# A change to a kernel

A Trainium2 kernel in raw Bass. Each change is traced through the code before it is run; then its result is given, and at the end why.

## The inputs

The reference program's inputs, by name, type and shape:

~~~text
x: float32 [32, 56, 128]
ctx_1024: float32 [32, 1500, 128]
L0_attn_Wq: float32 [128, 128]
L0_attn_Wk: float32 [128, 128]
L0_attn_Wv: float32 [128, 128]
L0_attn_Wa: float32 [128, 16]
L0_attn_Wg: float32 [128, 128]
L0_attn_Wo: float32 [128, 128]
L0_attn_A_log: float32 [16]
L0_attn_dt_bias: float32 [16]
L0_attn_rms_w: float32 [8]
L0_xattn_Wq: float32 [128, 128]
L0_xattn_bq: float32 [128]
L0_xattn_Wk: float32 [128, 128]
L0_xattn_bk: float32 [128]
L0_xattn_Wv: float32 [128, 128]
L0_xattn_bv: float32 [128]
L0_ffn_Wr: float32 [8, 128]
L0_ffn_Wg: float32 [8, 512, 128]
L0_ffn_Wu: float32 [8, 512, 128]
L0_ffn_Wd: float32 [8, 128, 512]
L1_attn_wq: float32 [128, 128]
L1_attn_wk: float32 [128, 128]
L1_attn_wv: float32 [128, 128]
L1_attn_wo: float32 [128, 128]
L1_xattn_Wq: float32 [128, 128]
L1_xattn_bq: float32 [128]
L1_xattn_Wk: float32 [128, 128]
L1_xattn_bk: float32 [128]
L1_xattn_Wv: float32 [128, 128]
L1_xattn_bv: float32 [128]
L1_xattn_Wo: float32 [128, 128]
L1_xattn_bo: float32 [128]
L1_ffn_router_w: float32 [128, 8]
L1_ffn_w1: float32 [8, 128, 512]
L1_ffn_b1: float32 [8, 512]
L1_ffn_w2: float32 [8, 512, 128]
L1_ffn_b2: float32 [8, 128]
L1_ffn_sw1: float32 [128, 512]
L1_ffn_sb1: float32 [512]
L1_ffn_sw2: float32 [512, 128]
L1_ffn_sb2: float32 [128]
~~~

## The kernel

This version passes the check below. Parts that the changes do not touch are left out, as marked.

~~~python
from contextlib import ExitStack
import numpy as np
import concourse.bass as bass
from concourse import mybir
F32 = mybir.dt.float32
F32R = mybir.dt.float32r
ALU = mybir.AluOpType
ACT = mybir.ActivationFunctionType
AX_X = mybir.AxisListType.X
B, L, D = 32, 56, 128
NT = B * L
S = 1500
H, DH = 16, 8
G, HG = 4, 4
CH = 4
CW = NT // CH
PAIRS = B // 2
ST, SW = 12, S // 12
SB = 500
# ... lines 20 to 65 left out
    return np.concatenate(parts, axis=1), at
def spread(ap, axis, n):
    ap = ap.unsqueeze(axis)
    shape = list(ap.shape)
    shape[axis] = n
    return ap.broadcast_to(shape)
def chunk(t, c):
    return t[:, c * CW:(c + 1) * CW]
class Flow:
    CREDIT = 2
    def __init__(self, sem, per=1):
        self.sem, self.per = sem, per
    def inc(self, instruction):
        instruction.then_inc(self.sem, 1)
    def wait(self, engine, slot, k=None):
        k = self.per if k is None else k
        engine.wait_ge(self.sem, slot * self.per + (self.CREDIT * self.per + k))
def give(engine, *flows):
    for f in flows:
        engine.sem_inc(f.sem, f.CREDIT * f.per)
def rolled(engine, n, slot, lag=None, slot2=None):
# ... lines 87 to 110 left out
class Shared:
    def semaphore(self, name):
        self.semaphores.append(self.nc.alloc_semaphore(name=name))
        return self.semaphores[-1]
def normalize(g, tag):
    nc = g.nc
    with ExitStack() as ctx:
        sem = lambda n: g.semaphore(f"{tag}_{n}")
        sq = ctx.enter_context(nc.sbuf_tensor(f"{tag}_sq", [128, NT], F32))
        sd = ctx.enter_context(nc.sbuf_tensor(f"{tag}_sd", [128, NT], F32))
        centred, squared, var_done, logged, rooted, normed = (
# ... lines 122 to 153 left out
def setup(g):
    nc = g.nc
    with ExitStack() as ctx:
        stream_in, filled = g.semaphore("stream_in"), g.semaphore("filled")
# ... lines 158 to 189 left out
def retention(g):
    nc, c_ = g.nc, g.c
    with ExitStack() as ctx:
        sem = lambda n: g.semaphore(f"ret_{n}")
        sb = lambda n, s, t=F32: ctx.enter_context(nc.sbuf_tensor(f"ret_{n}", s, t))
        qt = sb("qt", [128, NT])
        xk = sb("xk", [128, 2, NT])
        ot = sb("ot", [128, NT])
# ... lines 198 to 201 left out
        projected, squared, summed, rooted, scaled, copied = (
# ... lines 203 to 284 left out
        part = [sb(f"part{u}", [128, 2, 2 * L]) for u in range(2)]
        qb = [sb(f"qb{u}", [128, 2, H, L]) for u in range(2)]
        dm = [sb(f"dm{u}", [128, H, L]) for u in range(2)]
        vs = [sb(f"vs{u}", [128, D]) for u in range(2)]
# ... lines 289 to 292 left out
        parted, spreadq, dmade, v_out, v_copied, d_out, exped, masked, scored, weighed, pved, own, reduced = (
# ... lines 294 to 304 left out
                            t = nc.gpsimd.tensor_tensor(qb[u][:, k], spread(q, 1, H), spread(c_["head_of"], 2, L), ALU.mult)
# ... lines 306 to 321 left out
                            mm = nc.tensor.matmul(g.ps[:, 2 + k, 0:CW], c_["after"], dm[u][:, 8 * k:8 * k + 8, :], start=True, stop=True)
# ... lines 323 to 422 left out
def project_back(g, tag, weight, source, bias=None):
    nc = g.nc
    with ExitStack() as ctx:
        projected, added = (g.semaphore(f"{tag}_{n}") for n in ("projected", "added"))
# ... lines 427 to 442 left out
def context_attention(g):
    nc, c_ = g.nc, g.c
    scale = 1.0 / float(np.float32(D) ** 0.5)
    with ExitStack() as ctx:
        sem = lambda n: g.semaphore(f"ctx_{n}")
        flow = lambda n, per=1: Flow(sem(n), per)
        sb = lambda n, s, t=F32: ctx.enter_context(nc.sbuf_tensor(f"ctx_{n}", s, t))
        qq = sb("qq", [128, 2, NT])
        zt = sb("zt", [128, NT])
        q_out, q_done, k_out, k_done = sem("q_out"), sem("q_done"), sem("k_out"), sem("k_done")
# ... lines 453 to 473 left out
        ct = [sb(f"ct{k}", [128, 3, SB]) for k in range(2)]
        part = [sb(f"part{u}", [128, 2, 2 * L]) for u in range(2)]
# ... lines 476 to 479 left out
        loaded = [sem(f"loaded{w}") for w in range(4)]
        parted, turned, c_copied, scored, peaked, exped, inverted, p_turned, p_copied, pved, divided, z_turned, z_copied = (
            flow(n, k) for n, k in (("parted", 1), ("turned", 6), ("c_copied", 6), ("scored", 1), ("peaked", 3), ("exped", 1),
                                    ("inverted", 1), ("p_turned", 3), ("p_copied", 3), ("pved", 1), ("divided", 1), ("z_turned", 1), ("z_copied", 1)))
        SUMS, TURN = slice(0, 128), slice(128, 256)
        with nc.Block() as block:
# ... lines 486 to 496 left out
            def _(pe):
# ... lines 498 to 509 left out
                def weigh(p, w):
                    z_copied.wait(pe, p - 1)
                    for n in range(3):
                        p_copied.wait(pe, p, n + 1)
                        for t in range(4 * n, 4 * n + 4):
                            for k in range(2):
                                mm = nc.tensor.matmul(g.bank(7)[64 * k:64 * k + L, SUMS], pt[:, t, 64 * k:64 * k + L], cx[w][k][:, t, :],
                                                      start=(t == 0), stop=(t == ST - 1), skip_group_check=True)
                    pved.inc(mm)
# ... lines 519 to 553 left out
            def _(act):
                give(act, c_copied, exped)
                def exponentials(p, u):
# ... lines 557 to 559 left out
                    exped.inc(nc.scalar.activation(pr[u][:].rearrange("p (n s) -> p n s", n=3), g.ps[:, 4:7, 0:SB], ACT.Exp,
                                                   bias=small[:, u, 2:3], scale=scale, accum_out=small[:, u, 3:4]))
# ... lines 562 to 571 left out
            def _(dve):
# ... lines 573 to 592 left out
                def peaks(p, u):
                    scored.wait(dve, p)
                    exped.wait(dve, p - 2)
                    c = g.bank(6)[:, SB + 4:SB + 5]
                    peaked.inc(v.tensor_reduce(small[:, u, 0:1], g.ps[:, 4:7, 0:SB], mybir.AxisListType.XY, ALU.max))
                    peaked.wait(dve, p, 1)
                    peaked.inc(v.tensor_tensor(small[:, u, 1:2], small[:, u, 0:1], c, ALU.add))
                    peaked.wait(dve, p, 2)
                    peaked.inc(v.tensor_scalar(small[:, u, 2:3], c, small[:, u, 1:2], scale, ALU.subtract, ALU.mult))
# ... lines 602 to 619 left out
def choose(g, tag, router, capacity=None):
    nc, c_ = g.nc, g.c
    with ExitStack() as ctx:
        sem = lambda n: g.semaphore(f"{tag}_{n}")
        sb = lambda n: ctx.enter_context(nc.sbuf_tensor(f"{tag}_{n}", [128, TT, E], F32))
        sc, hot1, hot2, rest, tmp, w1, w2, pos1, pos2, scan = (sb(n) for n in ("sc", "hot1", "hot2", "rest", "tmp", "w1", "w2", "pos1", "pos2", "scan"))
        row = ctx.enter_context(nc.sbuf_tensor(f"{tag}_row", [128, 8, TT], F32))
        logits_out, centred, exped, stepped, counted, ready, weights_out, copied, kept = (
# ... lines 628 to 631 left out
        with nc.Block() as block:
# ... lines 633 to 648 left out
            def _(act):
                act.wait_ge(centred, 1)
                nc.scalar.activation(sc[:], tmp[:], ACT.Exp).then_inc(exped, 1)
                act.wait_ge(weights_out, 1)
                for k in range(4):
                    n = min(4, TT - 4 * k) * 128
                    nc.scalar.copy(g.ct[:, k * 512:k * 512 + n], g.bank(5 + k if k < 3 else 0)[0:E, 0:n]).then_inc(copied, 1)
                act.wait_ge(copied, 4)
            @block.sync
            def _(sp):
                sp.wait_ge(copied, 4)
                sp.dma_start(g.ct_dram, g.ct[:]).then_inc(kept, 16)
                sp.wait_ge(kept, 16)
            @block.vector
            def _(dve):
# ... lines 664 to 671 left out
                v.tensor_tensor(tmp[:], tiles(0), wide(0), ALU.subtract).then_inc(centred, 1)
                dve.wait_ge(exped, 1)
# ... lines 674 to 714 left out
                v.tensor_tensor(w1[:], w1[:], wide(5), ALU.mult).then_inc(ready, 1)
def experts_relu(g):
    nc, c_ = g.nc, g.c
    UN = CH * FT
    with ExitStack() as ctx:
        sem = lambda n: g.semaphore(f"ffn_{n}")
        flow = lambda n, per=1: Flow(sem(n), per)
        sb = lambda n, s, t=F32: ctx.enter_context(nc.sbuf_tensor(f"ffn_{n}", s, t))
# ... lines 723 to 727 left out
        loaded = [sem(f"loaded{u}") for u in range(2)]
        zeroed, added = sem("zeroed"), sem("added")
        scaled, up_out, rectified, hidden, down_out = (flow(n, k) for n, k in (
            ("scaled", CH), ("up_out", UN), ("rectified", UN), ("hidden", UN), ("down_out", UN)))
        with nc.Block() as block:
            @block.sync
            def _(sp):
                def slot(e, u, h):
                    down_out.wait(sp, e - 2)
                    sp.dma_start(wg[u][:], g.d["FWgT"][e]).then_inc(loaded[u], 16)
                    sp.dma_start(wu[u][:], g.d["FWuT"][e]).then_inc(loaded[u], 16)
                    sp.dma_start(wd[u][:].rearrange("p (f d) -> p f d", d=D), g.d["FWdT"][e].rearrange("(f p) d -> p f d", p=128)).then_inc(loaded[u], 16)
                    sp.dma_start(cb[u][:], spread(g.ct_dram[e], 0, 128)).then_inc(loaded[u], 16)
                rolled(sp, E, slot)
            @block.tensor
            def _(pe):
# ... lines 744 to 752 left out
                def slot(e, u, h):
                    for j in range(UN):
                        c, f = divmod(j, FT)
                        if j == 0:
                            pe.wait_ge(loaded[u], 64 * h + 64)
# ... lines 758 to 779 left out
            def _(dve):
                nc.vector.memset(zeros[:], 0.0).then_inc(zeroed, 1)
                give(dve, scaled, hidden)
                def slot(e, u, h):
                    dve.wait_ge(loaded[u], 64 * h + 64)
# ... lines 785 to 793 left out
                for c in range(CH):
                    nc.vector.tensor_tensor(chunk(g.xt, c), chunk(g.xt, c), g.bank(c)[:, 0:CW], ALU.add).then_inc(added, 1)
# ... lines 796 to 799 left out
def causal_attention(g):
    nc, c_ = g.nc, g.c
    scale = DH ** -0.5
    with ExitStack() as ctx:
        sem = lambda n: g.semaphore(f"rot_{n}")
        flow = lambda n, per=1: Flow(sem(n), per)
        sb = lambda n, s, t=F32: ctx.enter_context(nc.sbuf_tensor(f"rot_{n}", s, t))
        xq = sb("xq", [128, 2, NT])
        kt, ot = sb("kt", [128, NT]), sb("ot", [128, NT])
        turned = sb("turned", [128, 2, CW])
        qt = xq[:, 1, :]
        q_out, q_read, half, whole, copied = sem("q_out"), sem("q_read"), sem("half"), sem("whole"), sem("copied")
        sums_begun = sem("sums_begun")
        with nc.Block() as block:
            @block.tensor
            def _(pe):
                n = 0
                for c in range(CH):
                    for plain, swapped in (("RwqT", "RwqS"), ("RwkT", "RwkS")):
# ... lines 819 to 821 left out
                        nc.tensor.matmul(g.bank(2 * (n % 2) + 1)[:, 0:CW], g.w[swapped][:], chunk(g.xn, c), start=True, stop=True).then_inc(q_out, 1)
                        n += 1
            @block.scalar
            def _(act):
                nc.scalar.copy(xq[:, 0, :], g.xn[:]).then_inc(copied, 1)
                act.wait_ge(copied, 1)
            @block.vector
            def _(dve):
                n = 0
                for c in range(CH):
                    for to in (qt, kt[:]):
                        dve.wait_ge(q_out, n + 1)
# ... lines 834 to 836 left out
                        nc.vector.tensor_tensor(wide(turned[:, 1, :]), wide(g.bank(2 * (n % 2) + 1)[:, 0:CW]), by("sin"), ALU.mult).then_inc(half, 1)
                        dve.wait_ge(half, n + 1)
                        nc.vector.tensor_tensor(chunk(to, c), turned[:, 0, :], turned[:, 1, :], ALU.add).then_inc(whole, 1)
                        dve.wait_ge(whole, n + 1)
                        n += 1
        part = [sb(f"part{u}", [128, 2, 2 * L]) for u in range(2)]
# ... lines 843 to 845 left out
        vs = [sb(f"vs{u}", [128, 2, D]) for u in range(2)]
# ... lines 847 to 849 left out
        parted, spreadk, v_out, v_copied, scored, hidden, peaked, centred, exped, summed, divided, p_turned, p_copied, pved, own, reduced = (
# ... lines 851 to 853 left out
        padded = sem("padded")
        with nc.Block() as block:
            @block.gpsimd
            def _(pool):
                give(pool, spreadk, centred)
                def slot(p, u, h, scores, weights, sums):
                    if scores:
                        scored.wait(pool, p - 2)
# ... lines 862 to 865 left out
                    if weights:
                        peaked.wait(pool, p - 1)
# ... lines 868 to 871 left out
            def _(pe):
                give(pe, v_out, scored, p_turned, pved)
                def slot(p, u, h, scores, weights, sums):
# ... lines 875 to 891 left out
                    if scores:
                        v_copied.wait(pe, p - 1)
# ... lines 894 to 898 left out
                    if sums:
                        q = p - 2
                        p_copied.wait(pe, q)
                        v_copied.wait(pe, q)
                        own.wait(pe, q - 1)
# ... lines 904 to 914 left out
            def _(act):
                give(act, parted, v_copied, exped, p_copied)
                def slot(p, u, h, scores, weights, sums):
                    if scores:
                        scored.wait(act, p - 2)
                        v_out.wait(act, p - 2)
# ... lines 921 to 930 left out
                    if scores:
                        v_out.wait(act, p)
# ... lines 933 to 936 left out
            def _(dve):
# ... lines 938 to 941 left out
                def slot(p, u, h, scores, weights, sums):
                    if scores:
                        scored.wait(dve, p)
# ... lines 945 to 951 left out
                    if weights:
                        q, a = p - 1, ss[1 - u]
                        exped.wait(dve, q)
                        summed.inc(nc.vector.tensor_reduce(st[:, 1 - u, 1, :], a[:], AX_X, ALU.add))
                        summed.wait(dve, q, 1)
                        summed.inc(nc.vector.reciprocal(st[:, 1 - u, 2, :], st[:, 1 - u, 1, :]))
                        summed.wait(dve, q, 2)
                        p_turned.wait(dve, q - 2)
                        divided.inc(nc.vector.tensor_tensor(pp[1 - u][:, :, 0:L], a[:], spread(st[:, 1 - u, 2, :], 2, L), ALU.mult))
                    if sums:
# ... lines 962 to 964 left out
                        mask = c_["head_in_group"].rearrange("p (n v) -> p v n", v=2)
                        for k in range(2):
                            t = nc.vector.tensor_tensor(om[:, k], g.ps[:, 6:8, k * 2 * L:(k + 1) * 2 * L].rearrange("p v (n i) -> p v n i", i=L),
                                                        spread(mask, 3, L), ALU.mult)
                        own.inc(t)
                        own.wait(dve, q)
                        reduced.inc(nc.vector.tensor_reduce(ot[:, bass.ds(q * (2 * L), 2 * L)].rearrange("p (k i) -> p k i", k=2),
                                                            om[:].rearrange("p k v n i -> p k i (v n)"), AX_X, ALU.add))
                staged(dve, PAIRS, slot)
                reduced.wait(dve, PAIRS - 1)
        project_back(g, "roto", g.w["RwoT"][:], ot[:])
def head_attention(g):
    nc, c_ = g.nc, g.c
# ... lines 978 to 984 stand in the diff
        sb = lambda n, s, t=F32: ctx.enter_context(nc.sbuf_tensor(f"hat_{n}", s, t))
# ... lines 986 to 1023 stand in the diff
                        k_low.wait(sp, q)
                        scored.wait(sp, q - 2)
                        for n, part in enumerate((kh[1 - u], kl, kh[1 - u])):
                            for j in range(G):
                                sp.dma_start(k3[1 - u][32 * n:32 * n + 32, j, :].bitcast(F32), part[32 * j:32 * j + 32, :].bitcast(F32)).then_inc(placed[1 - u], 16)
# ... lines 1029 to 1049 stand in the diff
                        picked.wait(pe, q - 1)
                        v_copied.wait(pe, q)
                    for n, w in ((0, 3), (3, 1)):
# ... lines 1053 to 1124 stand in the diff
                for c in range(CH):
                    for n in range(2):
                        mm = nc.tensor.matmul(g.bank(c)[:, 0:CW], g.w[f"HWo{n}"][:], chunk(ot[:, n, :], c), start=(n == 0), stop=(n == 1))
                    mm.then_inc(projected, 1)
# ... lines 1129 to 1154 stand in the diff
                                    act.wait_ge(placed[u], 12 * 16 * h)
                            k_out.wait(act, p, n + 1)
                            k_high.inc(nc.scalar.activation(kh[u][:, n * SB:(n + 1) * SB], g.bank(MISC)[:, 0:SB], ACT.Identity, bias=g.w["Hbk"][:, 0:1]))
                            k_low.wait(act, p - 1, n + 1)
                            k_full.inc(nc.scalar.activation(kf[:, n * SB:(n + 1) * SB], g.bank(MISC)[:, 0:SB], ACT.Identity, bias=g.w["Hbk"][:, 0:1]))
# ... lines 1160 to 1183 stand in the diff
                            cols = slice(n * SB, (n + 1) * SB)
                            k_high.wait(pool, p, n + 1)
                            k_full.wait(pool, p, n + 1)
                            k_low.inc(nc.gpsimd.tensor_tensor(kl[:, cols], kf[:, cols], kh[u][:, cols].bitcast(F32), ALU.subtract))
                staged(pool, B, slot)
# ... lines 1189 to 1200 stand in the diff
                    own.inc(v.tensor_tensor(om[:], g.bank(PV)[:, 0:3 * L].rearrange("p (h i) -> p h i", h=3),
                                            spread(c_["head_of_three"], 2, L), ALU.mult))
                    own.wait(dve, q)
                    normed.wait(dve, q - 1)
# ... lines 1205 to 1261 stand in the diff
                normed.wait(dve, B - 1)
                for c in range(CH):
                    for n in range(2):
                        t = v.tensor_scalar(chunk(ot[:, n, :], c), chunk(ot[:, n, :], c), g.w["Hbv2"][:, n:n + 1], None, ALU.add)
                    t.then_inc(biased, 1)
                for c in range(CH):
                    dve.wait_ge(projected, c + 1)
                    x = chunk(g.xt, c)
                    v.scalar_tensor_tensor(out=x, in0=g.bank(c)[:, 0:CW], scalar=g.w["Hbo"][:, 0:1], in1=x, op0=ALU.add, op1=ALU.add).then_inc(added, 1)
                dve.wait_ge(added, CH)
def staged(engine, n, slot):
    slot(0, 0, 0, True, False, False)
    slot(1, 1, 0, True, True, False)
# ... lines 1275 to 1281 left out
def experts_silu(g):
    nc, c_ = g.nc, g.c
    UN = CH * FT
    N = E + 1
    with ExitStack() as ctx:
        sem = lambda n: g.semaphore(f"moe_{n}")
        flow = lambda n, per=1: Flow(sem(n), per)
        sb = lambda n, s, t=F32: ctx.enter_context(nc.sbuf_tensor(f"moe_{n}", s, t))
# ... lines 1290 to 1294 left out
        loaded = [sem(f"loaded{u}") for u in range(2)]
        tenthed, kept, weights_in, added = sem("tenthed"), sem("kept"), sem("weights_in"), sem("added")
        up_out, rectified, hidden, down_out = (flow(n, UN) for n in ("up_out", "rectified", "hidden", "down_out"))
        with nc.Block() as block:
            @block.sync
            def _(sp):
                sp.wait_ge(tenthed, 1)
                sp.dma_start(g.ct9_dram[E:N], tenth[:]).then_inc(kept, 16)
                sp.dma_start(g.ct9_dram[0:E], g.ct[:]).then_inc(kept, 16)
                sp.wait_ge(kept, 32)
                sp.dma_start(cts[:], g.ct9_dram).then_inc(weights_in, 16)
                def slot(e, u, h):
                    down_out.wait(sp, e - 2)
                    sp.dma_start(w1[u][:], g.d["Mw1"][e]).then_inc(loaded[u], 16)
                    sp.dma_start(w2[u][:].rearrange("p (f d) -> p f d", d=D), g.d["Mw2"][e].rearrange("(f p) d -> p f d", p=128)).then_inc(loaded[u], 16)
                    sp.dma_start(b1[u][:], g.d["Mb1"][e]).then_inc(loaded[u], 16)
                    sp.dma_start(cb[u][:], spread(g.ct9_dram[e], 0, 128)).then_inc(loaded[u], 16)
                rolled(sp, N, slot)
            @block.tensor
            def _(pe):
# ... lines 1315 to 1323 left out
                def slot(e, u, h):
                    for j in range(UN):
                        c, f = divmod(j, FT)
                        if j == 0:
                            pe.wait_ge(loaded[u], 64 * h + 64)
# ... lines 1329 to 1338 left out
            def _(act):
                give(act, rectified)
                def slot(e, u, h):
                    act.wait_ge(loaded[u], 64 * h + 64)
# ... lines 1343 to 1348 left out
            def _(dve):
                nc.vector.memset(tenth[:], 0.1).then_inc(tenthed, 1)
                give(dve, hidden)
                def slot(e, u, h):
                    dve.wait_ge(loaded[u], 64 * h + 64)
# ... lines 1354 to 1359 left out
                for c in range(CH):
                    nc.vector.tensor_tensor(chunk(g.xt, c), chunk(g.xt, c), g.bank(c)[:, 0:CW], ALU.add).then_inc(added, 1)
# ... lines 1362 to 1364 left out
    experts_silu(g)
def padded_heads(a):
    out = np.zeros((2, G, 32, a.shape[1]), a.dtype)
    by_head = a.reshape(G, HG, DH, a.shape[1])
    for i in range(3):
        out[0, :, 9 * i:9 * i + DH] = by_head[:, i]
    out[1, :, 0:DH] = by_head[:, 3]
    return out.reshape(2, 128, a.shape[1])
SMALL = {
    "Wq": ("L0_attn_Wq", lambda a: a), "Wk": ("L0_attn_Wk", lambda a: a), "Wv": ("L0_attn_Wv", lambda a: a),
    "Wa": ("L0_attn_Wa", lambda a: a), "Wg": ("L0_attn_Wg", lambda a: a), "Wo": ("L0_attn_Wo", lambda a: a),
    "A_log": ("L0_attn_A_log", lambda a: np.tile(a, (128, 1))), "dt_bias": ("L0_attn_dt_bias", lambda a: np.tile(a, (128, 1))),
    "FWrT": ("L0_ffn_Wr", lambda a: a.T), "Rrouter": ("L1_ffn_router_w", lambda a: a),
# ... lines 1378 to 1385 stand in the diff
    "HWo0": ("L1_xattn_Wo", lambda a: padded_heads(a.T)[0]), "HWo1": ("L1_xattn_Wo", lambda a: padded_heads(a.T)[1]),
    "Hbo": ("L1_xattn_bo", lambda a: a[:, None]),
    "XWq": ("L0_xattn_Wq", lambda a: a), "XWkT": ("L0_xattn_Wk", lambda a: a.T), "XWv": ("L0_xattn_Wv", lambda a: a),
    "Xbq": ("L0_xattn_bq", lambda a: a[:, None]), "Xbk": ("L0_xattn_bk", lambda a: a[:, None]), "Xbv": ("L0_xattn_bv", lambda a: a[:, None]),
    "rms_w": ("L0_attn_rms_w", lambda a: np.tile(a, H)[:, None]),
}
def layouts(inputs):
    x = {"xT": inputs["x"].reshape(NT, D).T, "consts": constants()[0], "ctx": inputs["ctx_1024"],
         "FWgT": inputs["L0_ffn_Wg"].transpose(0, 2, 1), "FWuT": inputs["L0_ffn_Wu"].transpose(0, 2, 1),
         "FWdT": inputs["L0_ffn_Wd"].transpose(0, 2, 1), "ctxT": inputs["ctx_1024"].transpose(0, 2, 1),
         "Mw1": np.concatenate([inputs["L1_ffn_w1"], inputs["L1_ffn_sw1"][None]]),
         "Mw2": np.concatenate([inputs["L1_ffn_w2"], inputs["L1_ffn_sw2"][None]]),
         "Mb1": np.concatenate([inputs["L1_ffn_b1"], inputs["L1_ffn_sb1"][None]]).reshape(E + 1, FT, 128).transpose(0, 2, 1),
# ... lines 1399 to 1402 left out
def decoder(nc, d, out, upto=99):
    g = Shared()
    g.nc, g.d, g.small = nc, d, list(SMALL) + ["Mb2"]
    with ExitStack() as ctx:
        g.semaphores = []
        sb = lambda n, s, t=F32: ctx.enter_context(nc.sbuf_tensor(n, s, t))
        g.xt, g.xn = sb("xt", [128, NT]), sb("xn", [128, NT])
# ... lines 1410 to 1414 left out
        g.ps = ctx.enter_context(nc.psum_tensor("banks", [128, 8, 512], F32))
        g.bank = lambda k: g.ps[:, k, :]
        g.ct = sb("ct", [E, NT])
# ... lines 1418 to 1446 left out
~~~

## The check

Each version is built for the chip and then run in the instruction-level simulator with its race detector on. The run must end, and the outputs must be finite and agree with the reference within bounds. A version can fail by a data race, a semaphore race, a deadlock, NaN or inf, wrong values, a read of memory that it has not written, or a refusal by the build. The simulator fills memory that was never written with NaN and refuses most reads of bytes that still belong to an earlier tile. The race detector takes semaphore waits and drains, with what follows from them, as order. Queue order serves between TensorE's matmuls and transposes, except in the row-tile case below; on another engine it does not order a compute instruction's write after an earlier compute instruction's read, whatever the distance. It also counts as data races, when nothing orders them, two engines on one PSUM bank and 32-partition quadrant, reads included; two matmuls from different row tiles of one tiling mode into one bank and quadrant; and two Pool instructions in which different Q7 cores both read or both write the same 16 partitions, the cores being counted from each operand's start partition. A wait on an engine's compute instruction covers its earlier compute instructions. Most reads of SBUF or PSUM bytes last written under another tensor's name are refused, padding included.

## Change 1, to the kernel above

~~~diff
--- before.py
+++ after.py
@@ -978,7 +978,11 @@
     scale = DH ** -0.5
     QW = HG * L
     V9 = DH + 1
-    PEAKS = 2 * G * 3
+    ROWS = H * L // 128
+    PEAKS = ROWS * 3
+    IT = ST // 2
+    AT = [5, 4, 4, 4, 4, 0]
+    BEFORE = [sum(AT[:i]) for i in range(IT)]
     with ExitStack() as ctx:
         sem = lambda n: g.semaphore(f"hat_{n}")
         flow = lambda n, per=1: Flow(sem(n), per)
@@ -986,38 +990,45 @@
         ct = [sb(f"ct{u}", [128, S]) for u in range(2)]
         kf, kl = sb("kf", [128, S]), sb("kl", [128, S], F32R)
         kh = [sb(f"kh{u}", [128, S], F32R) for u in range(2)]
-        qn = sb("qn", [128, L], F32R)
-        qm = [sb(f"qm{u}", [128, HG, L], F32R) for u in range(2)]
+        qm = [sb(f"qm{u}", [128, H, L], F32R) for u in range(2)]
         k3 = [sb(f"k3{u}", [128, G, S], F32R) for u in range(2)]
         q3 = [sb(f"q3{u}", [128, G, QW], F32R) for u in range(2)]
-        qf, qs = sb("qf", [96, G, L]), sb("qs", [96, G, L], F32R)
+        qs = sb("qs", [96, G, NT])
         vs = [sb(f"vs{u}", [SW, ST, H, V9]) for u in range(2)]
-        pb = [sb(f"pb{k}", [SW, H * L]) for k in range(3)]
-        tops, top = sb("tops", [128, 2 * G, 3]), sb("top", [128, 2 * G])
+        pb = [sb(f"pb{k}", [SW, H * L]) for k in range(4)]
+        tops, top = sb("tops", [128, ROWS, 3]), sb("top", [128, ROWS])
         om, on, rc = sb("om", [128, 3, L]), sb("on", [128, 2, L]), sb("rc", [128, 2, L])
         ot = sb("ot", [128, 2, NT])
         loaded, placed = ([sem(f"{n}{u}") for u in range(2)] for n in ("loaded", "placed"))
-        (n_out, n_copied, n_spread, k_full, v_out, v_copied, q_out, q_split, q_spread, peak_out, peaked, topped, top_out, shifted, k_out, k_high, k_low,
+        (qm_made, k_full, v_out, v_copied, q_spread, peak_out, peaked, topped, top_out, shifted, k_out, k_high, k_low,
          scored, exped, summed, own, picked, sum_out, inverted, normed) = (flow(n, k) for n, k in (
-            ("n_out", 1), ("n_copied", 1), ("n_spread", 1), ("k_full", 3),
-            ("v_out", 3), ("v_copied", 3), ("q_out", 1), ("q_split", 3), ("q_spread", 1), ("peak_out", PEAKS), ("peaked", PEAKS),
+            ("qm_made", 1), ("k_full", 3), ("v_out", 3), ("v_copied", 3), ("q_spread", 1), ("peak_out", PEAKS), ("peaked", PEAKS),
             ("topped", 1), ("top_out", 1), ("shifted", 1), ("k_out", 3), ("k_high", 3), ("k_low", 3),
             ("scored", ST), ("exped", ST), ("summed", ST), ("own", 1), ("picked", 2), ("sum_out", 1), ("inverted", 1), ("normed", 1)))
         projected, filled, added, biased = sem("projected"), sem("filled"), sem("added"), sem("biased")
+        q_out, q_full, q_high, q_low, q_in = (sem(n) for n in ("q_out", "q_full", "q_high", "q_low", "q_in"))
         MISC, PV, PK, LAST = 7, 6, 4, 5
-        NEXT, SUMS = G * L, G * L + L
-        V_AT, Q_AT, K_AT = 1, 5, 7
-        AT = [2, 3, 3, 3, 2, 1, 2, 3, 3, 2, 0, 0]
-        BEFORE = [sum(AT[:t]) for t in range(ST)]
-        peak_of = lambda m: (m % G, (m // G) % 2, m // (2 * G))
+        qh, ql = ot[:, 0, :].bitcast(F32R), ot[:, 1, :]
+        peak_of = lambda m: (m % ROWS, m // ROWS)
+        from_third = lambda p: not isinstance(p, int) or p >= 3
         with nc.Block() as block:
             @block.sync
             def _(sp):
+                def spread_queries():
+                    for n, part in enumerate((g.xn, g.xn, ql)):
+                        if n == 0:
+                            sp.wait_ge(q_full, CH)
+                        if n == 2:
+                            sp.wait_ge(q_low, CH)
+                        for j in range(G):
+                            sp.dma_start(qs[32 * n:32 * n + 32, j, :], part[32 * j:32 * j + 32, :]).then_inc(q_in, 16)
                 def slot(p, u, h, keys, maxima, sums):
                     if keys:
                         v_out.wait(sp, p - 2)
                         k_out.wait(sp, p - 2)
                         sp.dma_start(ct[u][:], g.d["ctxT"][p]).then_inc(loaded[u], 16)
+                    if isinstance(p, int) and p == 1:
+                        spread_queries()
                     if maxima:
                         q = p - 1
                         k_high.wait(sp, q)
@@ -1029,21 +1040,22 @@
                 staged(sp, B, slot)
             @block.tensor
             def _(pe):
-                give(pe, n_out, v_out, q_out, peak_out, top_out, k_out, scored, summed, sum_out)
-                pe.wait_ge(filled, 7)
+                give(pe, v_out, peak_out, top_out, k_out, scored, summed, sum_out)
+                for c in range(CH):
+                    nc.tensor.matmul(g.bank(c)[:, 0:CW], g.w["HWqT"][:], chunk(g.xn, c), start=True, stop=True).then_inc(q_out, 1)
                 def sum_weights(q):
                     picked.wait(pe, q)
-                    normed.wait(pe, q - 1)
-                    nc.tensor.matmul(g.bank(MISC)[:, SUMS:SUMS + L], c_["spread_sum"], on[:, 0, :], start=True, stop=True)
-                    sum_out.inc(nc.tensor.matmul(g.bank(MISC)[:, SUMS + L:SUMS + 2 * L], c_["spread_sum4"], on[:, 1, :], start=True, stop=True))
+                    inverted.wait(pe, q - 1)
+                    nc.tensor.matmul(g.bank(MISC)[:, 0:L], c_["spread_sum"], on[:, 0, :], start=True, stop=True)
+                    sum_out.inc(nc.tensor.matmul(g.bank(MISC)[:, L:2 * L], c_["spread_sum4"], on[:, 1, :], start=True, stop=True))
                 def peaks(q, u, m0, n):
                     for m in range(m0, m0 + n):
-                        peaked.wait(pe, *((q, m - 1) if m >= 2 else (q - 1, PEAKS - 1 + m)))
+                        peaked.wait(pe, *((q, m - 1) if m >= 2 else (q - 1, PEAKS)))
                         if m == 1:
                             shifted.wait(pe, q - 1)
-                        j, r, c = peak_of(m)
-                        peak_out.inc(nc.tensor.matmul(g.bank(PK + m % 2)[0:2 * L, 0:SB], qm[1 - u][32 * j:32 * j + 32, 2 * r:2 * r + 2, :],
-                                                      kh[1 - u][32 * j:32 * j + 32, c * SB:(c + 1) * SB], start=True, stop=True))
+                        r, c = peak_of(m)
+                        peak_out.inc(nc.tensor.matmul(g.bank(PK + m % 2)[:, 0:SB], qm[u][:].rearrange("p h i -> p (h i)")[:, r * 128:r * 128 + 128],
+                                                      kh[u][:, c * SB:(c + 1) * SB], start=True, stop=True))
                 def weigh(q, u, t):
                     exped.wait(pe, q, t + 1)
                     if t == 0:
@@ -1053,72 +1065,72 @@
                         for j in range(G):
                             mm = nc.tensor.matmul(g.bank(PV)[32 * j:32 * j + V9 * w, n * L:(n + w) * L],
                                                   vs[u][:, t, HG * j + n:HG * j + n + w, :].rearrange("p h e -> p (h e)"),
-                                                  pb[t % 3][:, (HG * j + n) * L:(HG * j + n + w) * L],
+                                                  pb[t % 4][:, (HG * j + n) * L:(HG * j + n + w) * L],
                                                   start=(t == 0 and n == 0), stop=(t == ST - 1), skip_group_check=True)
                     summed.inc(mm)
+                def score(q, u, t):
+                    exped.wait(pe, *((q, t - 1) if t >= 2 else (q - 1, ST - 1 + t)))
+                    for j in range(G):
+                        mm = nc.tensor.matmul(g.bank(2 * (t % 2) + j // 2)[0:SW, (j % 2) * QW:(j % 2 + 1) * QW],
+                                              k3[u][:, j, t * SW:(t + 1) * SW], q3[u][:, j, :], start=True, stop=True)
+                    scored.inc(mm)
+                def values(q, u, n):
+                    if n == 0:
+                        k_full.wait(pe, q)
+                    else:
+                        v_copied.wait(pe, q, n)
+                    for i in range(4 * n, 4 * n + 4):
+                        mm = nc.tensor.matmul(g.bank(MISC)[0:SW, (i % 4) * D:(i % 4 + 1) * D], ct[u][:, i * SW:(i + 1) * SW],
+                                              g.w["HWvT"][:], start=True, stop=True)
+                    v_out.inc(mm)
+                def some_keys(p, u, h, n):
+                    if n == 0:
+                        pe.wait_ge(loaded[u], 16 * h + 16)
+                        v_copied.wait(pe, p - 1)
+                        inverted.wait(pe, p - 3)
+                    else:
+                        k_full.wait(pe, p, n)
+                    k_out.inc(nc.tensor.matmul(g.bank(MISC)[:, 0:SB], g.w["HWkT"][:], ct[u][:, n * SB:(n + 1) * SB], start=True, stop=True))
                 def slot(p, u, h, keys, maxima, sums):
-                    for t in range(ST):
+                    for i in range(IT):
                         if sums:
                             q = p - 2
-                            if t == 0:
+                            if i == 0:
+                                if isinstance(p, int) and p == 2:
+                                    pe.wait_ge(filled, 7)
                                 q_spread.wait(pe, q)
                                 shifted.wait(pe, q)
                                 pe.wait_ge(placed[u], 12 * 16 * h)
-                            exped.wait(pe, *((q, t - 1) if t >= 2 else (q - 1, ST - 1 + t)))
-                            for j in range(G):
-                                mm = nc.tensor.matmul(g.bank(2 * (t % 2) + j // 2)[0:SW, (j % 2) * QW:(j % 2 + 1) * QW],
-                                                      k3[u][:, j, t * SW:(t + 1) * SW], q3[u][:, j, :], start=True, stop=True)
-                            scored.inc(mm)
+                            score(q, u, 2 * i)
+                            score(q, u, 2 * i + 1)
+                            if i == 0 and from_third(p):
+                                weigh(p - 3, 1 - u, ST - 2)
+                                weigh(p - 3, 1 - u, ST - 1)
                         if maxima:
-                            if t == 0:
-                                n_spread.wait(pe, p - 1)
+                            if i == 0:
+                                qm_made.wait(pe, p - 1)
                                 k_high.wait(pe, p - 1)
-                            peaks(p - 1, u, BEFORE[t], min(2, AT[t]))
-                        if maxima and 0 <= t - V_AT < 3:
-                            n = t - V_AT
-                            if n == 0:
-                                k_full.wait(pe, p - 1)
-                            else:
-                                v_copied.wait(pe, p - 1, n)
-                            for i in range(4 * n, 4 * n + 4):
-                                mm = nc.tensor.matmul(g.bank(MISC)[0:SW, (i % 4) * D:(i % 4 + 1) * D], ct[1 - u][:, i * SW:(i + 1) * SW],
-                                                      g.w["HWvT"][:], start=True, stop=True)
-                            v_out.inc(mm)
-                        if t == Q_AT:
+                            if i == IT - 1:
+                                topped.wait(pe, p - 1)
+                                top_out.inc(nc.tensor.matmul(g.bank(LAST)[96:96 + ROWS, 0:128], top[:], c_["minus_ident"], start=True, stop=True))
+                            peaks(p - 1, 1 - u, BEFORE[i], min(2, AT[i]))
+                            if i < 3:
+                                values(p - 1, 1 - u, i)
+                        if keys and i >= 3 and i < IT - 1:
+                            some_keys(p, u, h, i - 3)
+                        if maxima:
+                            peaks(p - 1, 1 - u, BEFORE[i] + min(2, AT[i]), AT[i] - min(2, AT[i]))
+                        if sums and i >= 1:
+                            weigh(p - 2, u, 2 * i - 2)
+                            weigh(p - 2, u, 2 * i - 1)
+                        if keys and i == IT - 1:
+                            some_keys(p, u, h, i - 3)
+                        if i == 2 and sums and from_third(p):
                             if maxima:
-                                v_copied.wait(pe, p - 1, 3)
-                                for j in range(G):
-                                    mm = nc.tensor.matmul(g.bank(MISC)[0:96, j * L:(j + 1) * L], g.w["HWq3"][:, 96 * j:96 * j + 96],
-                                                          g.xn[:, bass.ds((p - 1) * L, L)], start=True, stop=True)
-                                q_out.inc(mm)
-                            if keys:
-                                n_out.inc(nc.tensor.matmul(g.bank(MISC)[:, NEXT:NEXT + L], g.w["HWqT"][:], g.xn[:, bass.ds(p * L, L)],
-                                                           start=True, stop=True))
-                            if sums and (not isinstance(p, int) or p >= 3):
-                                sum_weights(p - 3)
-                        if keys and 0 <= t - K_AT < 3:
-                            n = t - K_AT
-                            if n == 0:
-                                pe.wait_ge(loaded[u], 16 * h + 16)
-                                q_split.wait(pe, p - 1, 1)
-                                n_copied.wait(pe, p)
-                                normed.wait(pe, p - 3)
-                            else:
-                                k_full.wait(pe, p, n)
-                            k_out.inc(nc.tensor.matmul(g.bank(MISC)[:, 0:SB], g.w["HWkT"][:], ct[u][:, n * SB:(n + 1) * SB], start=True, stop=True))
-                        if maxima and t == 10:
-                            topped.wait(pe, p - 1)
-                            top_out.inc(nc.tensor.matmul(g.bank(LAST)[96:96 + 2 * G, 0:2 * L], top[0:2 * L, :], c_["minus_ident"][0:2 * L, 0:2 * L],
-                                                         start=True, stop=True))
-                        if maxima:
-                            peaks(p - 1, u, BEFORE[t] + min(2, AT[t]), AT[t] - min(2, AT[t]))
-                        if t == 0 and sums and (not isinstance(p, int) or p >= 3):
-                            weigh(p - 3, 1 - u, ST - 1)
-                        if t == 2 and sums:
-                            weigh(p - 2, u, 0)
-                        if t >= 2 and sums:
-                            weigh(p - 2, u, t - 1)
+                                v_copied.wait(pe, p - 1)
+                            sum_weights(p - 3)
                 staged(pe, B, slot)
+                weigh(B - 1, 1, ST - 2)
                 weigh(B - 1, 1, ST - 1)
                 sum_weights(B - 1)
                 pe.wait_ge(biased, CH)
@@ -1129,26 +1141,26 @@
             @block.scalar
             def _(act):
                 give(act, v_copied, k_full, k_high, exped)
+                for c in range(CH):
+                    act.wait_ge(q_full, c + 1)
+                    nc.scalar.copy(chunk(qh, c), chunk(g.xn, c)).then_inc(q_high, 1)
                 def slot(p, u, h, keys, maxima, sums):
-                    for t in range(ST):
+                    for i in range(IT):
                         if sums:
                             q = p - 2
-                            scored.wait(act, q, t + 1)
-                            summed.wait(act, *((q, t - 2) if t >= 3 else (q - 1, ST - 2 + t)))
-                            exped.inc(nc.scalar.activation(pb[t % 3][:].rearrange("p (n i) -> p n i", n=2), g.ps[0:SW, 2 * (t % 2):2 * (t % 2) + 2, 0:2 * QW],
-                                                           ACT.Exp, scale=scale))
-                        if maxima and 0 <= t - V_AT < 3:
-                            n = t - V_AT
-                            v_out.wait(act, p - 1, n + 1)
-                            if n == 0:
+                            for t in (2 * i, 2 * i + 1):
+                                scored.wait(act, q, t + 1)
+                                summed.wait(act, *((q, t - 3) if t >= 4 else (q - 1, ST - 3 + t)))
+                                exped.inc(nc.scalar.activation(pb[t % 4][:].rearrange("p (n i) -> p n i", n=2), g.ps[0:SW, 2 * (t % 2):2 * (t % 2) + 2, 0:2 * QW],
+                                                               ACT.Exp, scale=scale))
+                        if maxima and i < 3:
+                            v_out.wait(act, p - 1, i + 1)
+                            if i == 0:
                                 summed.wait(act, p - 3)
-                            v_copied.inc(nc.scalar.copy(vs[1 - u][:, 4 * n:4 * n + 4, :, 0:DH],
+                            v_copied.inc(nc.scalar.copy(vs[1 - u][:, 4 * i:4 * i + 4, :, 0:DH],
                                                         g.bank(MISC)[0:SW, :].rearrange("p (t h e) -> p t h e", t=4, e=DH)))
-                        if maxima and t == Q_AT:
-                            q_split.wait(act, p - 1, 1)
-                            q_split.inc(nc.scalar.copy(qs[:], qf[:]))
-                        if keys and 0 <= t - K_AT < 3:
-                            n = t - K_AT
+                        if keys and i >= 3:
+                            n = i - 3
                             if n == 0:
                                 peak_out.wait(act, p - 2)
                                 if not isinstance(p, int) or p >= 2:
@@ -1160,24 +1172,21 @@
                 staged(act, B, slot)
             @block.gpsimd
             def _(pool):
-                give(pool, q_spread, n_spread, k_low)
-                pool.wait_ge(filled, 7)
+                give(pool, q_spread, qm_made, k_low)
+                pool.wait_ge(q_full, CH)
                 def slot(p, u, h, keys, maxima, sums):
                     if maxima:
                         q = p - 1
-                        q_split.wait(pool, q, 2)
-                        k_low.wait(pool, q)
-                        q_split.inc(nc.gpsimd.tensor_tensor(qs[64:96], qf[64:96], qs[64:96].bitcast(F32), ALU.subtract))
-                        q_split.wait(pool, q)
+                        if isinstance(p, int) and p == 1:
+                            pool.wait_ge(q_in, 12 * 16)
                         scored.wait(pool, q - 2)
                         for j in range(G):
-                            t = nc.gpsimd.tensor_tensor(q3[1 - u][0:96, j, :].rearrange("p (h i) -> p h i", h=HG), spread(qs[:, j, :], 1, HG),
+                            t = nc.gpsimd.tensor_tensor(q3[1 - u][0:96, j, :].rearrange("p (h i) -> p h i", h=HG), spread(qs[:, j, bass.ds(q * L, L)], 1, HG),
                                                         spread(c_["head_in_group"][0:96], 2, L), ALU.mult)
                         q_spread.inc(t)
                     if keys:
-                        n_copied.wait(pool, p)
                         peak_out.wait(pool, p - 2)
-                        n_spread.inc(nc.gpsimd.tensor_tensor(qm[u][:], spread(qn[:], 1, HG), spread(c_["head_in_group"], 2, L), ALU.mult))
+                        qm_made.inc(nc.gpsimd.tensor_tensor(qm[u][:], spread(g.xn[:, bass.ds(p * L, L)], 1, H), spread(c_["head_of"], 2, L), ALU.mult))
                         if not isinstance(p, int) or p >= 1:
                             pool.wait_ge(placed[1 - u], 12 * 16 * (h + u))
                         for n in range(3):
@@ -1189,12 +1198,18 @@
             @block.vector
             def _(dve):
                 v = nc.vector
+                for c in range(CH):
+                    dve.wait_ge(q_out, c + 1)
+                    v.tensor_scalar(chunk(g.xn, c), g.bank(c)[:, 0:CW], g.w["Hbq"][:, 0:1], None, ALU.add).then_inc(q_full, 1)
+                for c in range(CH):
+                    dve.wait_ge(q_full, c + 1)
+                    dve.wait_ge(q_high, c + 1)
+                    v.tensor_tensor(chunk(ql, c), chunk(g.xn, c), chunk(qh, c).bitcast(F32), ALU.subtract).then_inc(q_low, 1)
                 v.memset(g.bank(PV), 0.0).then_inc(filled, 1)
                 for u in range(2):
-                    v.memset(k3[u][96:128].bitcast(F32), 1.0).then_inc(filled, 1)
                     v.memset(q3[u][96:128].bitcast(F32), 0.0).then_inc(filled, 1)
                     v.memset(vs[u][:, :, :, DH:V9], 1.0).then_inc(filled, 1)
-                dve.wait_ge(filled, 7)
+                    v.memset(k3[u][96:128].bitcast(F32), 1.0).then_inc(filled, 1)
                 def pick(q):
                     summed.wait(dve, q)
                     picked.wait(dve, q - 1)
@@ -1205,57 +1220,39 @@
                     picked.inc(v.tensor_reduce(on[:, 0, :], om[:].rearrange("p h i -> p i h"), AX_X, ALU.add))
                     picked.inc(v.tensor_copy(on[:, 1, :], g.bank(PV)[:, 3 * L:4 * L]))
                 def divide(q):
+                    if isinstance(q, int) and q == 0:
+                        dve.wait_ge(q_in, 12 * 16)
                     sum_out.wait(dve, q)
-                    inverted.inc(v.reciprocal(rc[:], g.bank(MISC)[:, SUMS:SUMS + 2 * L].rearrange("p (n i) -> p n i", n=2)))
+                    inverted.inc(v.reciprocal(rc[:], g.bank(MISC)[:, 0:2 * L].rearrange("p (n i) -> p n i", n=2)))
                     inverted.wait(dve, q)
                     normed.inc(v.tensor_tensor(ot[:, :, bass.ds(q * L, L)], on[:], rc[:], ALU.mult))
-                give(dve, n_copied, q_split, peaked, topped, shifted, own, picked, inverted, normed)
+                give(dve, peaked, topped, shifted, own, picked, inverted, normed)
                 def slot(p, u, h, keys, maxima, sums):
-                    def from_queries():
-                        older = sums and (not isinstance(p, int) or p >= 3)
-                        if maxima:
-                            q_out.wait(dve, p - 1)
-                        if keys:
-                            n_out.wait(dve, p)
-                        if older:
-                            sum_out.wait(dve, p - 3)
+                    if sums and from_third(p):
+                        pick(p - 3)
+                    for i in range(IT):
                         if maxima:
                             q = p - 1
-                            q_spread.wait(dve, q - 1)
-                            q_split.inc(v.tensor_tensor(qf[:], g.bank(MISC)[0:96, 0:G * L].rearrange("p (g i) -> p g i", g=G),
-                                                        spread(g.w["Hbq3"][0:96, :], 2, L), ALU.add))
-                        if keys:
-                            n_spread.wait(dve, p - 1)
-                            n_copied.inc(v.tensor_scalar(qn[:], g.bank(MISC)[:, NEXT:NEXT + L], g.w["Hbq"][:, 0:1], None, ALU.add))
-                        if older:
+                            for m in range(BEFORE[i], BEFORE[i] + AT[i]):
+                                peak_out.wait(dve, q, m + 1)
+                                if m == 0:
+                                    topped.wait(dve, q - 1)
+                                r, n = peak_of(m)
+                                peaked.inc(v.tensor_reduce(tops[:, r, n:n + 1], g.bank(PK + m % 2)[:, 0:SB], AX_X, ALU.max))
+                        if i == 2 and sums and from_third(p):
                             divide(p - 3)
-                    if not maxima:
-                        if sums:
-                            pick(p - 3)
-                        from_queries()
-                    for m in range(PEAKS if maxima else 0):
-                        if m == 2 and sums and (not isinstance(p, int) or p >= 3):
-                            pick(p - 3)
-                        if m == BEFORE[Q_AT + 1]:
-                            from_queries()
-                        q = p - 1
-                        peak_out.wait(dve, q, m + 1)
-                        if m == 0:
-                            topped.wait(dve, q - 1)
-                        j, r, n = peak_of(m)
-                        peaked.inc(v.tensor_reduce(tops[0:2 * L, 2 * j + r, n:n + 1], g.bank(PK + m % 2)[0:2 * L, 0:SB], AX_X, ALU.max))
                     if maxima:
                         q = p - 1
                         peaked.wait(dve, q)
                         top_out.wait(dve, q - 1)
-                        topped.inc(v.tensor_reduce(top[0:2 * L, :], tops[0:2 * L], AX_X, ALU.max))
-                    if maxima:
-                        q = p - 1
+                        topped.inc(v.tensor_reduce(top[:], tops[:], AX_X, ALU.max))
                         top_out.wait(dve, q)
                         scored.wait(dve, q - 2)
-                        shifted.inc(v.tensor_tensor(q3[1 - u][96:96 + 2 * G].rearrange("p g (c i) -> p (g c) i", c=2),
-                                                    spread(g.bank(LAST)[96:96 + 2 * G, 0:2 * L], 1, 2 * G),
-                                                    spread(c_["own_chunk"][96:96 + 2 * G], 2, 2 * L), ALU.mult))
+                        if isinstance(q, int) and q <= 1:
+                            dve.wait_ge(filled, 7)
+                        shifted.inc(v.tensor_tensor(q3[1 - u][96:96 + ROWS].rearrange("p g c -> p (g c)").rearrange("p (r x) -> p r x", r=ROWS),
+                                                    spread(g.bank(LAST)[96:96 + ROWS, 0:128], 1, ROWS),
+                                                    spread(c_["own_chunk"][96:96 + ROWS, 0:ROWS], 2, 128), ALU.mult))
                 staged(dve, B, slot)
                 pick(B - 1)
                 divide(B - 1)
@@ -1378,8 +1375,6 @@
     "RwqT": ("L1_attn_wq", lambda a: a.T), "RwqS": ("L1_attn_wq", lambda a: a.T),
     "RwkT": ("L1_attn_wk", lambda a: a.T), "RwkS": ("L1_attn_wk", lambda a: a.T),
     "RwvT": ("L1_attn_wv", lambda a: a.T), "RwoT": ("L1_attn_wo", lambda a: a.T),
-    "HWq3": ("L1_xattn_Wq", lambda a: np.repeat(a.T.reshape(D, G, 1, 32), 3, axis=2).reshape(D, G * 96)),
-    "Hbq3": ("L1_xattn_bq", lambda a: np.tile(a.reshape(G, 32).T, (4, 1))),
     "HWqT": ("L1_xattn_Wq", lambda a: a.T), "Hbq": ("L1_xattn_bq", lambda a: a[:, None]),
     "HWkT": ("L1_xattn_Wk", lambda a: a.T), "Hbk": ("L1_xattn_bk", lambda a: a[:, None]), "HWvT": ("L1_xattn_Wv", lambda a: a.T),
     "Hbv2": ("L1_xattn_bv", lambda a: padded_heads(a[:, None])[:, :, 0].T),
~~~

### Trace

1. Hunks in order.
- Constants: `ROWS`=896//128=7, `PEAKS`=21, `IT`=6, `AT` sums to 21, `BEFORE`=[0,5,9,13,17,21].
- Buffers: `qn`, `qf` go; `qm` grows to [128,16,56]; `qs` becomes F32 [96,4,1792]; `pb` has four slots; `tops`/`top` become 7 rows; `qh`, `ql` are views of `ot`.
- Semaphores: five query flows go; `qm_made` and plain `q_out,q_full,q_high,q_low,q_in` come.
- sync: `spread_queries` at p==1, 12 DMAs.
- tensor: queries projected up front into banks 0-3; slots run six double steps; the `filled` wait moves to p==2; `sum_weights` uses bank 7 columns 0:112.
- scalar: `qh` copies; two exponentials per step.
- gpsimd: `q3` from `qs`; `qm` from `g.xn`.
- vector: writes `g.xn`, `ql`; new peak, `topped`, `shifted` shapes.
- `SMALL` loses `HWq3`, `Hbq3`.

2. Does overwriting `g.xn` race? PE reads chunk c and increments `q_out`; DVE waits `q_out` c+1, then writes that chunk. ACT waits `q_full` c+1, Pool and the DMAs wait `q_full` 4. DVE waits both `q_full` and `q_high` before `ql`. Each reader has a wait.

3. `ot` holds `qh` and `ql`, then `divide` writes results there. Could `divide(0)` overwrite `ql` before a DMA reads it? It waits `q_in` 192 when q is the int 0. Should slot 3 be dynamic, `sum_out(0)` still follows weights(0), which follow scores(0), then `q_spread(0)`, and Pool issued that only after `pool.wait_ge(q_in, 12 * 16)`. The `qh` reads precede `q_low`, which the third DMA group waits. Ordered both ways.

4. Values of the split: `qs` rows 0:64 hold full q, rows 64:96 q minus its rounding. The Pool product into F32R `q3` rounds the first two, and multiplies by a 0/1 mask. `k3` blocks are kh, kl, kh, so the three products are high·high, high·low, low·high, as before.

5. Row numbering: `qm` flattened column is 56h+i, cut into seven 128s. `q3[96:103]` flattened as g·224+h·56+i gives the same number because head = 4g+h. `own_chunk` was used as 8 rows by 8 chunks; its top-left 7x7 part keeps each row with its own chunk. `top` [128,7] against `minus_ident` [128,128] gives [7,128], placed at partition 96, a legal column tile. `minus_ident` was sliced to 112 before, so its full width rests on a left-out line.

6. Banks 4 and 5: peak m waits `peaked(q,m-1)`, so m=2 waits for reduction 0. For m=0,1 the wait is all 21 of q-1; at q=0 that is -21+42+21=42, the credit. `top_out` writes bank 5 after `topped`, which follows all peaks; the next peak m=1 waits `shifted`, which follows the DVE read. Peak m=0 uses bank 4. No overlap.

7. Four `pb` slots: exp t replaces the data of weigh t-4, whose count is t-3; the code waits `summed(q,t-3)`. For t=0..3 it waits 9..12 of q-1, at q=0 giving 21..24 against a credit of 24. Scores 0 and 1 wait exps 10 and 11 of q-1; later t waits exp t-2. Both pairs of banks are safe.

8. Could the doubled step deadlock? Slot 3: PE scores 0,1 of batch 1, then weighs 10,11 of batch 0. DVE starts with `pick(0)`, waiting exactly those; PE reaches peaks only afterwards. ACT exps 2,3 need weighs 10,11, issued already. At i=1 PE scores 2,3 need exps 0,1; weigh(1,·,0) needs `picked(0)`, done. At i=2 values 2 needs ACT's second copy, which needs exps 2,3. `sum_weights(0)` then needs ACT's third copy, after exps 4,5, whose scores stand earlier on PE and which need weighs 0,1 from i=1. DVE's `divide(0)` follows reductions 9..12, whose peak matmuls are all issued before `sum_weights`. At i=3 keys wait `inverted(0)`. No cycle appears.

9. Bank 7: values wait `k_full(q)` or `v_copied`; sums wait the third `v_copied`; keys wait `v_copied(p-1)` and `inverted(p-3)`. At p=33 there are no values or keys, and `sum_weights(30)` waits `inverted(29)`. Without the dropped `normed(q-1)` wait, DVE still waits `normed(q-1)` in `pick`, before it rewrites `on` there and `rc` in `divide`.

10. Tail: PE weighs 10,11 of batch 31 after the last slot; `pick(31)` waits them, `sum_weights(31)` waits `picked`, and `divide(31)` follows. The projections wait `biased`; banks 0-3 were last read by exps that weigh waited for.

11. `kh`, `qm`, `ct` parity: `peaks(p-1, 1-u, …)` reads `qm[1-u]`, batch p-1's slot. Pool rewrites `qm[u]` after `peak_out(p-2)`; ACT rewrites `kh[u]` after the same wait, and the printed `placed[u]` wait stands.

12. Pool and PE no longer wait `filled` at the start. Pool writes `q3` partitions 0:96, the memset 96:128. ACT writes `vs` columns 0:8 while the memset fills column 8: adjacent but disjoint bytes. DVE `shifted` waits 7 for q=0,1. PE waits 7 at p==2 before scores, covering the ones in `k3`, `vs`, the zeroed bank 6 and DVE's query reads of banks 0-3.

13. Operands: `shifted` has one PSUM input; both inputs start at partition 96. Pool touches only SBUF, operands from partition 0. Peak matmuls are 128x128 stationary with 500 columns. `tops` waits `topped(q-1)`, `top` waits `top_out(q-1)`.

14. Space: `qs` +26880 over old `qf`+`qs`, `qm` +5376, `pb` +3584, `qn` -224, `tops`/`top` -16, small weights about -1552: near +34000 bytes. Printed tensors: ct, kf/kl, kh 36000; qm 7168; k3 48000; q3 7168; qs 28672; vs 13824; pb 14336; small 1680; ot 14336; xt, xn 14336: 185520. `g.ct` adds 7168 and weights roughly 10500, near 203200. The Trainium skill gives about 208 KiB, 212992 bytes, as usable. Constants of around 5 KB would fit; their size is left out, so this stays open rather than a finding.

15. No unordered access, cycle or wrong index was found. The riskiest new access is `divide` writing over `ql`, closed by `dve.wait_ge(q_in, 12 * 16)` and by the chain through `q_spread`. The remaining doubt is SBUF space. The forecast is a pass.

Verdict before the run: it passes the check (chance of passing: 80 in 100).

### Result

The version passed the check. It also gave the right result on a Trainium2 chip.

## Why change 1 passed

A near version failed with a data race:

~~~text
PsumBankConflict: PSUM bank conflict (core 0): Activation READ(banks) and the earlier DVE READ(banks) both use PSUM bank 0, partitions 0-31, and nothing orders them: the earlier instruction is DVE instruction #652 and engine Activation is only synchronized with DVE instructions through #651.
[cut]
~~~

From that version to this one:

~~~diff
--- before.py
+++ after.py
@@ -1143,6 +1143,6 @@
                 give(act, v_copied, k_full, k_high, exped)
                 for c in range(CH):
-                    act.wait_ge(q_out, c + 1)
-                    nc.scalar.activation(chunk(qh, c), g.bank(c)[:, 0:CW], ACT.Identity, bias=g.w["Hbq"][:, 0:1]).then_inc(q_high, 1)
+                    act.wait_ge(q_full, c + 1)
+                    nc.scalar.copy(chunk(qh, c), chunk(g.xn, c)).then_inc(q_high, 1)
                 def slot(p, u, h, keys, maxima, sums):
                     for i in range(IT):
~~~

The place most easily broken is the start, where the queries in banks 0 to 3 are needed both in full and rounded. DVE reads each bank with `v.tensor_scalar(chunk(g.xn, c), g.bank(c)[:, 0:CW], ...)` and increments `q_full`. The passing ACT code waits `act.wait_ge(q_full, c + 1)` and copies `chunk(g.xn, c)`, so it reads SBUF only, after DVE's read and write.

The near version waited `q_out` and read `g.bank(c)[:, 0:CW]` itself. Both engines were then released by the same matmul and nothing ordered their reads. The message says so: Activation READ and DVE READ in bank 0, partitions 0-31, with ACT synchronized only through #651 and the DVE read being #652. The pair is likely the c = 0 ACT activation and DVE `tensor_scalar`.

The deciding rule stands in the check and the message: two engines on one bank and quadrant must be ordered, reads included. The Trainium skill's PSUM page agrees: ScalarE reads against VectorE reads raised the collision error in 20 of 20 executes. The near version on a chip is not run.

ACT's later reads of banks 0 to 3 wait `scored`. Before the first scores PE waits `filled` 7, whose memsets follow DVE's query reads.

The trace in hindsight. The forecast was right. Step 2 decided most of it: it records that ACT waits `q_full` c+1 and that every reader of `g.xn` has a wait. It uses that wait for SBUF only; it does not say that ACT thereby stays off banks 0 to 3 while DVE reads them, which is the risk the near version met. Step 12 adds that `filled` covers DVE's reads of those banks before scores. Step 15 named `divide` over `ql` as riskiest, a different place, and its closure holds. The result settles the space doubt of step 14 and the full-width `minus_ident` of step 5. Those two steps rested on left-out lines, and the weights figure in step 14 was an estimate.

To carry over. When two engines both need a matmul result from PSUM, check that their reads of one bank and quadrant are ordered with each other, not only with the matmul; reading the first engine's SBUF copy after its semaphore gives that order.
